# A change to a kernel

A Trainium2 kernel in Tile. Each change is traced through the code before it is run; then its result is given, and at the end why.

## The kernel

This version passes the check below. Parts that the changes do not touch are left out, as marked.

~~~python
from contextlib import ExitStack
import concourse.bass as bass
import concourse.tile as tile
from concourse import mybir
F32 = mybir.dt.float32
F32R = mybir.dt.float32r
BF16 = mybir.dt.bfloat16
I32 = mybir.dt.int32
AF = mybir.ActivationFunctionType
OP = mybir.AluOpType
AX = mybir.AxisListType
ET = mybir.EngineType
ds = bass.ds
PSUM = bass.MemoryType.PSUM
DRAM = bass.MemoryType.DRAM
P = 128
S = 14
D = 256
H = 4
F = 64
ZW = H * (F + 1)
ZR = ZW + H
WX = D + 2 * H + 1
EW = 3 * H // 2 + 1
LN_EPS = 1e-5
BN_EPS = 1e-5
SLOPE = 0.01
NEG = -1000.0
BIG = 1e30
XB_FROM = 8
TB = 4
LEAD = 2
LOOK = 3
RING = 5
YB = 8
SHORT = 7
XTB = 4
FIRST = 384
CH = 512
IN_RANGE = "the value is an id of a node, which the kinds of inputs bound"
def dram_view(ap, offset, dims):
    return bass.AP(tensor=ap.tensor, offset=ap.offset + offset, ap=dims)
def group_starts(nsub):
    return list(range(0, nsub, S)) + [nsub]
def gnn(ctx, tc, io, N, E):
    nc = tc.nc
    NSUB = -(-E // P)
    gs = group_starts(NSUB)
    G = len(gs) - 1
    KT = max(1, sum(t >= NSUB - 24 for t in gs[1:-1]))
    GU = NSUB // S
    GB = min(XB_FROM, G)
    NB = -(-N // P)
    NW = (NB + 1) * P
    SP_ = S * P
    def groups(g):
        return range(gs[g], gs[g + 1])
    def rows(t):
        return min(P, E - t * P)
    const = ctx.enter_context(tc.tile_pool(name="const", bufs=1))
    dram = ctx.enter_context(tc.tile_pool(name="dram", bufs=1, space=DRAM))
    z_tab = dram.tile([N, ZR], F32, name="z_tab")
    ed_tab = dram.tile([NW, EW], F32, name="ed_tab")
    xb_tab = dram.tile([N, D], F32, name="xb_tab")
    hT_tab = dram.tile([D, NW], F32, name="hT_tab")
    pen_tab = dram.tile([G, 3 * (P + 1)], F32, name="pen_tab")
    dl_tab = dram.tile([NSUB, P], BF16, name="dl_tab")
    nc.scalar.preload_act_table_set("natural_log_exp_and_others")
    src_sb = const.tile([P, NSUB], I32, name="src_sb")
    n0 = gs[1]
    nc.sync.dma_start(src_sb[:, :n0], io["src_p"][:, :n0])
    we_sb = const.tile([P, D], F32, name="we_sb")
    nc.scalar.dma_start(we_sb, io["W_edge"])
    be_bc = const.tile([P, D], F32, name="be_bc")
    nc.scalar.dma_start(be_bc, io["b_edge"].rearrange("o d -> (o d)").partition_broadcast(P))
    gf_i = const.tile([P, 2 * G], I32, name="gf_i")
    nc.scalar.dma_start(gf_i, io["gfl"].partition_broadcast(P))
    consts = const.tile([P, 2 * P + 1], F32, name="consts")
# ... lines 79 to 82 left out
    bias3 = const.tile([3, 2, D], BF16, name="bias3")
    def bias_rows(row):
        be3 = row[:1, :3 * D // 2].bitcast(BF16).rearrange("p (c d) -> p c d", c=3)
        br = row[:1, 2 * D:3 * D]
        nc.vector.tensor_copy(be3[:, 0], be_bc[:1])
        nc.vector.tensor_sub(br, be_bc[:1], be3[:, 0])
        nc.vector.tensor_copy(be3[:, 1], br)
        nc.vector.tensor_sub(be3[:, 2], br, be3[:, 1])
        for c in range(3):
            for i in range(2):
                nc.scalar.dma_start(bias3[c:c + 1, i], be3[:, c])
    nil = const.tile([P, 1, 1], F32, name="nil")
    nc.vector.memset(nil, 0.0)
    ones3 = const.tile([3, P], BF16, name="ones3")
    nc.vector.memset(ones3, 1.0)
    gf = const.tile([P, 2 * G], F32, name="gf")
    nc.vector.tensor_copy(gf, gf_i)
    first, last = gf[:, :G], gf[:, G:]
    dloc = const.tile([P, NSUB], F32, name="dloc")
    pen_f = const.tile([P, NSUB + 1], F32, name="pen_f")
    RG = 10
# ... lines 104 to 106 left out
    vio = const.tile([P, 2 * len(parts) + 8], F32, name="vio")
    nc.vector.memset(vio, 0.0)
    def minus_first(out, dst_i, firsts):
        k = firsts.shape[1]
        w = dst_i.shape[1]
        nc.vector.tensor_tensor(out.rearrange("p (g s) -> p g s", g=k), dst_i.rearrange("p (g s) -> p g s", g=k),
                                firsts.unsqueeze(2).to_broadcast([P, k, w // k]), op=OP.subtract)
    def positions(r, pool):
        c0, c1, firsts = parts[r]
        dst_i = pool.tile([P, RG * S], I32, tag="dst_i", name="dst_i")[:, :c1 - c0]
        nc.sync.dma_start(dst_i, io["dst_p"][:, c0:c1])
        yield
        yield
        minus_first(dloc[:, c0:c1], dst_i, firsts)
    def order(r, pool):
        c0, c1, _ = parts[r]
        dst_i = pool.tile([P, RG * S], I32, tag="dst_i", name="dst_i2")[:, :c1 - c0]
        nc.sync.dma_start(dst_i, io["dst_p"][:, c0:c1])
        dnx_i = pool.tile([P, RG * S], I32, tag="dnx_i", name="dnx_i")[:, :c1 - c0]
# ... lines 126 to 128 left out
        lf = pool.tile([P, RG * S], F32, tag="lf", name="lf")[:, :c1 - c0]
# ... lines 130 to 133 left out
    w1_sb = const.tile([P, 2, D], F32, name="w1_sb")
    w2_sb = const.tile([P, 2, D], F32, name="w2_sb")
    cols = const.tile([P, 4, 2], F32, name="cols")
    b1_c, b2_c, ga_c, bt_c = (cols[:, i, :] for i in range(4))
    ope = const.tile([P, 1], F32, name="ope")
    eps_c = const.tile([P, 1], F32, name="eps_c")
    fpart = const.tile([P, G], F32, name="fpart")
    eqn = const.tile([P, G], F32, name="eqn")
    ohlast = const.tile([P, G], F32, name="ohlast")
    negs = const.tile([P, 1], F32, name="negs")
    gout = const.tile([1, G], I32, name="gout")
    oidx = const.tile([P, KT], I32, name="oidx")
    trips = const.tile([1, 1], I32, name="trips")
    nbs = const.tile([P, G], F32, name="nbs")
    rnb = const.tile([P, G], F32, name="rnb")
    keep0 = const.tile([P, G], F32, name="keep0")
    whole0 = const.tile([P, G], F32, name="whole0")
    span_i = const.tile([1, G], I32, name="span_i")
    opem = const.tile([P, G], F32, name="opem")
    g_sum = const.tile([P, 2, G], F32, name="g_sum")
    g_mean = const.tile([P, 2, G], F32, name="g_mean")
    g_sq = const.tile([P, 2, G], F32, name="g_sq")
    wc = const.tile([P, 2, WX], F32, name="wc")
    def load_rest():
        if G > 1:
            nc.sync.dma_start(src_sb[:, n0:], io["src_p"][:, n0:])
        nc.scalar.dma_start(w1_sb, io["W1"].rearrange("(k p) f -> p k f", p=P))
        nc.scalar.dma_start(w2_sb, io["W2"].rearrange("(k p) f -> p k f", p=P))
        nc.scalar.dma_start(cols, io["cols"].rearrange("p (a c) -> p a c", c=2))
        nc.scalar.dma_start(ope, io["eps"].partition_broadcast(P))
# ... lines 164 to 187 left out
    def tables(psum, wk):
# ... lines 189 to 192 left out
        dg = wk.tile([P, G], F32, tag="hw", name="dg")
# ... lines 194 to 203 left out
        vsum = wk.tile([P, 1], F32, tag="vsum", name="vsum")
        nc.vector.tensor_reduce(vsum, vio, axis=AX.X, op=OP.add)
        nc.sync.dma_start(wc[:, :, :D], io["W_h"].rearrange("(k p) f -> p k f", p=P))
        att = wk.tile([P, 2, D], F32, tag="tt", name="att", bufs=1)
# ... lines 208 to 210 left out
        ws = wk.tile([P, D], F32, tag="ag", name="ws")
# ... lines 212 to 217 left out
        ones_m = wk.tile([P, P], F32, tag="mk", name="ones_m")
        nc.vector.memset(ones_m, 1.0 / D)
        nc.vector.memset(wc[:, :, WX - 1:], 1.0 / D)
        pm = psum.tile([P, WX - 1], F32, tag="pt", name="pm")
# ... lines 222 to 226 left out
        pv = psum.tile([1, 1], F32, tag="pt", name="pv")
        nc.tensor.matmul(pv, vsum, ones_m[:, :1], start=True, stop=True)
        yield
        tf = wk.tile([1, 1], F32, tag="vsum", name="tf")
        nc.vector.tensor_scalar(tf, pv, 0.0, None, op0=OP.is_gt)
        nc.vector.tensor_copy(trips, tf)
    def break_columns():
        h = NSUB // 2
        for c0, c1 in ((1, h), (h, NSUB)):
            nc.vector.tensor_tensor(pen_f[:, c0:c1], dloc[:, c0:c1], dloc[:, c0 - 1:c1 - 1], op=OP.not_equal)
            nc.vector.tensor_scalar(pen_f[:, c0:c1], pen_f[:, c0:c1], -BIG, None, op0=OP.mult)
            yield
        nc.vector.memset(pen_f[:, :GU * S].rearrange("p (g s) -> p g s", s=S)[:, :, 0], -BIG)
        for g in range(GU, G):
            nc.vector.memset(pen_f[:, gs[g]:gs[g] + 1], -BIG)
        nc.vector.memset(pen_f[:, NSUB:], -BIG)
    def break_rows(psum, wk):
        gi = wk.tile([P, 2], I32, tag="gi", name="gi", bufs=1)
# ... lines 245 to 248 left out
        fl = wk.tile([P, 2, G], F32, tag="fl", name="fl", bufs=1)
# ... lines 250 to 255 left out
        pr = psum.tile([P, 2, P], F32, tag="pt", name="pr")
# ... lines 257 to 259 left out
        gf2 = wk.tile([P, 2], F32, tag="gf2", name="gf2", bufs=1)
        nc.vector.tensor_copy(gf2, gi)
        fx = wk.tile([P, P + 1], F32, tag="fx", name="fx", bufs=1)
        lx = wk.tile([P, P + 1], F32, tag="lx", name="lx", bufs=1)
# ... lines 264 to 268 left out
        pen = wk.tile([P, 3, P + 1], F32, tag="pen", name="pen", bufs=1)
# ... lines 270 to 275 left out
    def place_rows(t0, psum, wk):
        w = min(P, NSUB - t0)
        pr = psum.tile([P, P], F32, tag="pt", name="pr2")
        nc.tensor.transpose(pr[:w], dloc[:, t0:t0 + w], ident)
        yield
        yield
        pb = wk.tile([P, P], BF16, tag="pb", name="pb")
        nc.scalar.copy(pb[:w], pr[:w])
        nc.sync.dma_start(dl_tab[t0:t0 + w], pb[:w])
    def rsqrt_steps(out, var, tmp):
        nc.scalar.activation(out, var, AF.Ln, bias=eps_c)
        nc.scalar.activation(out, out, AF.Exp, scale=-0.5)
        yield
        nc.vector.tensor_mul(tmp, out, out)
        yield
        nc.vector.scalar_tensor_tensor(tmp, var, LN_EPS, tmp, op0=OP.add, op1=OP.mult)
        yield
        nc.vector.tensor_scalar(tmp, tmp, -0.5, 1.5, op0=OP.mult, op1=OP.add)
        yield
        nc.vector.tensor_mul(out, out, tmp)
    def weave(*steps):
        todo = list(steps)
        while todo:
            todo = [s_ for s_ in todo if next(s_, True) is None]
    def rsqrt(*args):
        weave(rsqrt_steps(*args))
    def split3(out, v, pool):
        r = pool.tile(list(v.shape), F32, tag="split", name="split_r")
        nc.vector.tensor_copy(out[..., 0], v)
        nc.vector.tensor_sub(r, v, out[..., 0])
        nc.vector.tensor_copy(out[..., 1], r)
        nc.vector.tensor_sub(out[..., 2], r, out[..., 1])
    def rows_of(hw, psum, tag):
        p = psum.tile([P, D], F32, tag=tag, name="rows")
        for k in range(2):
            nc.tensor.transpose(p[:, k * P:(k + 1) * P], hw[:, k], ident)
        return p
    def finish(o, ag, h, rstd, pool):
        for _ in finish_steps(o, ag, h, rstd, pool):
            pass
    def finish_steps(o, ag, h, rstd, pool):
        den = ag[:, :, F]
        rd = pool.tile([P, H], F32, tag="rd", name="rd")
# ... lines 319 to 321 left out
        t = pool.tile([P, D], F32, tag="fin", name="fin")
# ... lines 323 to 326 left out
        s6 = pool.tile([P, 6], F32, tag="s6", name="s6")
        mv = pool.tile([P, 2], F32, tag="fmv", name="fmv")
        nc.vector.bn_stats(s6, t)
        nc.vector.bn_aggr(mv, s6)
        rs = pool.tile([P, 2], F32, tag="frs", name="frs")
# ... lines 332 to 338 left out
    tab = stage.enter_context(tc.tile_pool(name="tab", bufs=1))
    h2T = tab.tile([P, 2, NW], F32, name="h2T")
    eap = stage.enter_context(tc.tile_pool(name="eap", bufs=3))
# ... lines 342 to 345 left out
    stat = stage.enter_context(tc.tile_pool(name="stat", bufs=1))
    def mlp(hw, h2_dst, pool, pps, parts_=(None,), room=None):
        w = len(parts_) * P
        p1 = pps.tile([P, 2, w], F32, tag="pt", name="p1")
        r1 = pool.tile([P, 2, w], F32, tag="r1", name="r1", bufs=1)
# ... lines 351 to 360 left out
        p2 = pps.tile([P, 2, w], F32, tag="pt", name="p2")
# ... lines 362 to 373 left out
    def part_stats(g, pool):
        def part(p2):
            mk = pool.tile([P, P], F32, tag="mk", name="mk")
            nc.vector.tensor_scalar(mk, iota_r, nbs[:, g:g + 1], None, op0=OP.is_lt)
            pm = pool.tile([P, 2, P], F32, tag="pmk", name="pmk")
            for m in range(2):
                nc.vector.scalar_tensor_tensor(pm[:, m], p2[:, m], 1.0, mk, op0=OP.mult, op1=OP.mult,
                                               accum_out=g_sum[:, m, g:g + 1])
            nc.vector.tensor_scalar(g_mean[:, :, g], g_sum[:, :, g], rnb[:, g:g + 1], None, op0=OP.mult)
            for m in range(2):
                nc.vector.scalar_tensor_tensor(pm[:, m], mk, g_mean[:, m, g:g + 1], pm[:, m],
                                               op0=OP.mult, op1=OP.subtract)
                nc.scalar.activation(pm[:, m], pm[:, m], AF.Square, accum_out=g_sq[:, m, g:g + 1])
        return part
    def edge_messages(early, width, src_cols, ea, pool, gp, pe):
        xg = gp.tile([P, 2, D], F32, tag="xg", name="xg")
# ... lines 390 to 393 left out
        pt = pe.tile([P, 2, D], F32, tag="pe", name="pt")
# ... lines 395 to 398 left out
        tt = pool.tile([P, 2, D], F32, tag="tt", name="tt")
        nc.vector.tensor_add(tt[:, :width], pt[:, :width], xg[:, :width])
        return tt
    SG = max(0, G - 8)
    SE = G - SG + (SG > 0)
    ST = {}
    def merge(*args):
        for _ in merge_steps(*args):
            pass
# ... lines 408 to 421 left out
    def stats_early(pool, wk):
        for k, w in (("es", SE), ("em", SE), ("eq", SE), ("dif", SE)):
            ST[k] = pool.tile([P, 2, w], F32, name="st_" + k)
        en = ST["en"] = pool.tile([P, SE], F32, name="st_en")
        yield
        if SG > 0:
            rn = pool.tile([P, 1], F32, name="st_rn")
# ... lines 429 to 432 left out
            yield from merge_steps(ST["em"][:, :, 0], ST["eq"][:, :, 0], g_sum[:, :, :SG], g_mean[:, :, :SG], g_sq[:, :, :SG],
                  nbs[:, :SG], rn, wk.tile([P, D], F32, tag="dif", name="dif", bufs=1)[:, :2 * SG].rearrange("p (m g) -> p m g", m=2))
            nc.vector.tensor_scalar(ST["es"][:, :, 0], ST["em"][:, :, 0], en[:, :1], None, op0=OP.mult)
        nc.vector.tensor_copy(en[:, SE - G + SG:], nbs[:, SG:])
    def stats_of_groups(mv, mp):
        mean, var = mv[:, :, 0], mv[:, :, 1]
        for o, i in ((ST["es"], g_sum), (ST["em"], g_mean), (ST["eq"], g_sq)):
            nc.vector.tensor_copy(o[:, :, SE - G + SG:], i[:, :, SG:])
        merge(mean, var, ST["es"], ST["em"], ST["eq"], ST["en"], 1.0 / N, ST["dif"])
        nc.vector.tensor_scalar(var, var, 1.0 / N, 0.0, op0=OP.mult, op1=OP.max)
        nc.vector.tensor_add(mean, mean, b2_c)
    AHEAD = []
    with ExitStack() as st:
        gp = st.enter_context(tc.tile_pool(name="gp", bufs=11))
        ldp = st.enter_context(tc.tile_pool(name="ldp", bufs=1))
        wk = st.enter_context(tc.tile_pool(name="wk", bufs=2))
        hlp = st.enter_context(tc.tile_pool(name="hlp", bufs=6))
        ohp = st.enter_context(tc.tile_pool(name="ohp", bufs=3))
        pe = st.enter_context(tc.tile_pool(name="pe", bufs=4, space=PSUM))
        pg = st.enter_context(tc.tile_pool(name="pg", bufs=3, space=PSUM))
        pps = st.enter_context(tc.tile_pool(name="pps", bufs=1, space=PSUM))
        carried = [None]
        wide = pen_f.shape[1] >= TB * D
        def totals(g, acc, xw, hw):
            ag = wk.tile([P, D], F32, tag="ag", name="ag")
# ... lines 458 to 469 left out
            if g + 1 < G:
                end = nc.values_load(span_i[:1, g:g + 1], engines=[ET.DVE], min_val=0, max_val=P - 1,
                                     skip_runtime_bounds_check_because="the value is clamped")
                new = wk.tile([P, 2], F32, tag="carry", name="carry")
# ... lines 474 to 478 left out
        HW = {}
        room = [0, False]
        def flush(g, acc, xw):
            two = G - G % 2 - 2
            if g < two and g % 2 == 0:
                HW[g + 1] = wk.tile([P, 2, 2 * P], F32, tag="hw", name="hw")
# ... lines 485 to 487 left out
            if hw is None:
                hw = wk.tile([P, 2, P], F32, tag="hw", name="hw1")
# ... lines 490 to 498 left out
        def window(g):
            base = nc.values_load(gf_i[:1, g:g + 1], engines=[ET.SP], min_val=0,
                                  max_val=N - 1, skip_runtime_bounds_check_because=IN_RANGE)
            xw = wk.tile([P, D], F32, tag="xw", name="xw", bufs=3)
            nc.sync.dma_start(xw, io["x"][ds(base, P)])
            return xw
        def first_table():
# ... lines 506 to 511 left out
            for i in range(len(todo) + LEAD):
                if i < len(todo):
# ... lines 514 to 516 left out
                    else:
                        xr = gp.tile([P, TB, D], F32, tag="xr", name="xr", bufs=LEAD + (not wide))
# ... lines 519 to 527 left out
        def pieces(g):
            t0, t1 = gs[g], gs[g + 1]
            ea_t = eap.tile([P, SP_], F32, tag="ea", name="ea_t")
            cuts = [0, 2, 8, t1 - t0] if g == 0 else [0, t1 - t0]
            for c0, c1 in zip(cuts, cuts[1:]):
                if c1 > c0:
                    nc.sync.dma_start(ea_t[:, c0 * P:c1 * P], io["eaT"][:, (t0 + c0) * P:(t0 + c1) * P])
            for t in range(t0, t1):
                EA[t] = ea_t[:, (t - t0) * P:(t - t0 + 1) * P]
        def ahead():
            c0 = AHEAD[-1][1] if AHEAD else 0
            c1 = max([c for c in cuts if c0 <= c <= c0 + SP_ // 2], default=c0)
            if c1 > c0:
                xa = eap.tile([P, SP_], F32, tag="ea", name="ea_x")
                xa = xa[:, :2 * (c1 - c0)].rearrange("p (k n) -> p k n", k=2)
                nc.sync.dma_start(xa, io["xT"].rearrange("(k p) n -> p k n", p=P)[:, :, c0:c1])
                AHEAD.append((c0, c1, xa))
        def hot(g):
            n = gs[g + 1] - gs[g]
            oh = OH[g] = ohp.tile([P, S, P], F32R, tag="oh", name="oh")
# ... lines 548 to 560 left out
        def zeros():
            for c0 in range(0, NW, 640):
                nc.scalar.copy(h2T[:, :, c0:min(c0 + 640, NW)], nil.to_broadcast([P, 2, min(640, NW - c0)]))
                yield
        pairs_ = [(g, j0, min(2, gs[g + 1] - gs[g] - j0)) for g in range(G) for j0 in range(0, gs[g + 1] - gs[g], 2)]
        EA, OH, ACC, XW = {}, {}, {}, {}
        early = stats_early(stat, wk)
        PT, XG, HL = {}, {}, {}
        def fetch(k):
            g, j0, w = pairs_[k]
            XG[k] = gp.tile([P, 2, D], F32, tag="xg", name="xg")
            for i in range(w):
                t = gs[g] + j0 + i
                nc.gpsimd.indirect_dma_start(
                    out=XG[k][:, i, :], out_offset=None, in_=io["x"] if g < GB else xb_tab,
                    in_offset=bass.IndirectOffsetOnAxis(ap=src_sb[:, t:t + 1], axis=0))
        def features(k):
            g, j0, w = pairs_[k]
            pt = PT[k] = pe.tile([P, 2, D], F32, tag="pe", name="pt")
            if g < GB:
                nc.tensor.matmul(pt[:, :w], ones3, bias3[:, :w], start=True, stop=False)
            for i in range(w):
                nc.tensor.matmul(pt[:, i, :], EA.pop(gs[g] + j0 + i), we_sb, start=not g < GB, stop=(not g < GB or i == w - 1))
        def sums(k):
            g, j0, w = pairs_[k]
            nc.vector.tensor_add(PT[k][:, :w], PT[k][:, :w], XG.pop(k)[:, :w])
        def upper(k):
            g, j0, w = pairs_[k]
            HL[k] = hlp.tile([P, 2, 2, D], F32R, tag="hl", name="hl")
            nc.scalar.activation(HL[k][:, :w, 0], PT[k][:, :w], AF.Relu)
        def lower(k):
            g, j0, w = pairs_[k]
            nc.vector.scalar_tensor_tensor(HL[k][:, :w, 1], PT.pop(k)[:, :w], 0.0, HL[k][:, :w, 0].bitcast(F32),
                                           op0=OP.max, op1=OP.subtract)
        def add_up(k):
            g, j0, w = pairs_[k]
            n = gs[g + 1] - gs[g]
            if j0 == 0:
                ACC[g] = pg.tile([P, 2, D], F32, tag="acc", name="acc")
            hl = HL.pop(k)
            for i in range(w):
                nc.tensor.matmul(ACC[g].rearrange("p a d -> p (a d)"), OH[g][:, j0 + i],
                                 hl[:, i].rearrange("p a d -> p (a d)"), start=(j0 + i == 0), stop=(j0 + i == n - 1))
        K = len(pairs_)
        firsts_ = [k for k in range(K) if pairs_[k][1] == 0]
        lasts_ = [k for k in range(K) if k + 1 == K or pairs_[k + 1][1] == 0]
        TG = max(0, min(G - 3, GB + len(parts) + 2))
        with tc.manual_schedule(engines={ET.DVE, ET.PE, ET.Activation, ET.SP}):
            def run(gen):
                for _ in gen:
                    pass
            run(positions(0, ldp))
            pieces(0)
            bias_rows(gp.tile([P, TB * D], F32, tag="xr", name="row", bufs=LEAD + (not wide)))
# ... lines 615 to 627 left out
            def step(queue):
                while queue:
                    if next(queue[0], True) is None:
                        return True
                    queue.pop(0)
                return False
            def drive(k, hurry):
                for a in list(active):
                    if k >= a[0] and (a[2] > 0 or active[0] is a):
                        a[2] = next(a[1], 0)
                        if hurry and a[2] > 0 and k < K:
                            a[2] = next(a[1], 0)
                        if a[2] == 0:
                            active.remove(a)
                        else:
                            a[0] = k + (1 if hurry else abs(a[2]))
                            if a[2] < 0:
                                a[2] = -1
# ... lines 646 to 719 left out
    def middle(h2T, stats, ahead=()):
        with ExitStack() as st:
            mp = st.enter_context(tc.tile_pool(name="mp", bufs=1))
            BB = CH // P
            yp = st.enter_context(tc.tile_pool(name="yp", bufs=2))
            zp = st.enter_context(tc.tile_pool(name="zp", bufs=1))
            sm = st.enter_context(tc.tile_pool(name="sm", bufs=3))
            pz = st.enter_context(tc.tile_pool(name="pz", bufs=4, space=PSUM))
            hT = hT_tab.rearrange("(k p) n -> p k n", p=P)
            mv = mp.tile([P, 2, 2], F32, name="mv")
            mean, var = mv[:, :, 0], mv[:, :, 1]
            rs = mp.tile([P, 2], F32, name="rs")
            tmp = mp.tile([P, 2], F32, name="tmp")
            sc = mp.tile([P, 2], F32, name="sc")
            sh = mp.tile([P, 2], F32, name="sh")
            zero = zp.tile([P, 2, P], F32, name="zero")
            e_all = zp.tile([P, NB, H], F32, name="e_all")
            r_all = zp.tile([P, NB], F32, name="r_all")
            zts = [zp.tile([P, BB, ZR], F32, name=f"zt{i}") for i in range(3)]
            M = {}
            late = [ci for ci, (c0, c1) in enumerate(cs) if not any(a0 <= c0 and c1 <= a1 for a0, a1, _ in ahead)]
            def load(ci):
                c0, c1 = cs[ci]
                xt = yp.tile([P, 2, CH], F32, tag="xt", name="xt", bufs=XTB)
                nc.sync.dma_start(xt[:, :, :c1 - c0], io["xT"].rearrange("(k p) n -> p k n", p=P)[:, :, c0:c1])
                M["xt", ci] = xt[:, :, :c1 - c0]
# ... lines 746 to 749 left out
            def relus(ci, k):
                c0, c1 = cs[ci]
                if k == 0:
                    M["hn", ci] = yp.tile([P, 2, CH], F32, tag="hn", name="hn", bufs=5)
                nc.scalar.activation(M["hn", ci][:, k, :c1 - c0], h2T[:, k, c0:c1], AF.Relu,
                                     bias=sh[:, k:k + 1], scale=sc[:, k:k + 1])
            def add_x(ci):
                c0, c1 = cs[ci]
                hn = M["hn", ci][:, :, :c1 - c0]
                nc.vector.tensor_tensor(hn, hn, M.pop(("xt", ci)), op=OP.add)
                nc.sync.dma_start(hT[:, :, c0:c1], hn)
            def square(ci, k):
                c0, c1 = cs[ci]
                w = c1 - c0
                hn = M["hn", ci]
                if k == 1:
                    M["sq", ci] = yp.tile([P, 2, CH], F32, tag="sq", name="sq")
                    nc.vector.tensor_mul(M["sq", ci][:, 1, :w], hn[:, 1, :w], hn[:, 1, :w])
                else:
                    nc.scalar.activation(M["sq", ci][:, 0, :w], hn[:, 0, :w], AF.Square)
            def add_sq(ci):
                c0, c1 = cs[ci]
                sq = M["sq", ci][:, :, :c1 - c0]
                nc.vector.tensor_add(sq[:, 0], sq[:, 0], sq[:, 1])
            def products(ci):
# ... lines 775 to 777 left out
                for b in range((c1 - c0) // P):
                    if b % 2 == 0:
                        qs.append(pz.tile([P, 2, 4 * P], F32, tag="pz", name="q"))
# ... lines 781 to 786 left out
            def tables_out(ci):
# ... lines 788 to 791 left out
                mm = sm.tile([P, BB, 2], F32, tag="mm", name="mm")
                for q, j, n in two:
                    nc.vector.tensor_copy(mm[:, j:j + n], q[:, :n, WX - 1:WX + 1])
                var = sm.tile([P, BB], F32, tag="var", name="var")
                tm = sm.tile([P, BB], F32, tag="tm", name="tm")
# ... lines 797 to 805 left out
                for q, j, n in two:
# ... lines 807 to 810 left out
                    for b in range(n):
                        nc.scalar.activation(zt[:, j + b, :ZW].rearrange("p (h f) -> p h f", f=F + 1)[:, :, :F],
                                             q[:, b, :D].rearrange("p (h f) -> p h f", f=F), AF.Copy,
                                             scale=rr[:, j + b:j + b + 1])
# ... lines 815 to 819 left out
            def dst_table(b0, b1):
                e7 = zp.tile([P, b1 - b0, EW], F32, name=f"e7_{b0}")
                nc.vector.tensor_copy(e7[:, :, EW - 1], r_all[:, b0:b1])
                split3(e7.bitcast(BF16)[:, :, :3 * H].rearrange("p b (h c) -> p b h c", c=3), e_all[:, b0:b1], zp)
                nc.sync.dma_start(ed_tab[b0 * P:b1 * P].rearrange("(b p) d -> p b d", p=P), e7)
            nch = len(cs)
            half = nch // 2
            def at(f, i, *args):
                if 0 <= i < nch:
                    f(i, *args)
            with tc.manual_schedule(engines={ET.DVE, ET.PE, ET.Activation, ET.SP}):
# ... lines 831 to 838 left out
                for zt in zts:
                    nc.vector.memset(zt[:, :, :ZW].rearrange("p b (h f) -> p b h f", f=F + 1)[:, :, :, F:], 1.0)
                nc.sync.dma_start(hT[:, :, NB * P:], zero)
                nc.sync.dma_start(ed_tab[NB * P:], zero[:, 0, :EW])
                todo = late[XTB:]
                for i in range(nch + 3):
# ... lines 845 to 855 left out
                    if i >= 3:
                        at(add_x, i)
                        at(add_sq, i - 1)
                    if i in late and todo:
                        load(todo.pop(0))
                    if i - 3 == half:
                        dst_table(0, cs[half][1] // P)
                dst_table(cs[half][1] // P, NB)
    rest_ = ExitStack()
    rest_.enter_context(tc.manual_schedule(engines={ET.DVE, ET.PE, ET.Activation, ET.SP}))
    middle(h2T, stats_of_groups, AHEAD)
    stage.close()
    with ExitStack() as st:
        one = st.enter_context(tc.tile_pool(name="one2", bufs=1))
        ring = one.tile([P, RING * S, ZR], F32, name="ring")
        ohp = st.enter_context(tc.tile_pool(name="ohp2", bufs=2))
        wk = st.enter_context(tc.tile_pool(name="wk2", bufs=3))
        yp = st.enter_context(tc.tile_pool(name="yp2", bufs=YB))
        ps = st.enter_context(tc.tile_pool(name="ps2", bufs=1, space=PSUM))
        pa = st.enter_context(tc.tile_pool(name="pa2", bufs=2, space=PSUM))
        exs = ps.tile([P, 2, S * H], F32, name="exs")
        pds = [ps.tile([P, S, H, 3], F32, name=f"pds{i}") for i in range(2)]
        trbk = ps.tile([P, 2 * P + 4 * H], F32, name="trbk")
        niota = one.tile([P, 1], F32, name="niota")
        nc.vector.tensor_scalar(niota, iota_c, -1.0, None, op0=OP.mult)
        downs, ups = [], []
        for i in range(3):
            d_ = one.tile([H, P + 1], F32, name=f"down{i}")
            u_ = one.tile([H, P + 1], F32, name=f"up{i}")
            nc.vector.memset(d_, -BIG)
            nc.vector.memset(u_, -BIG)
            downs.append(d_)
            ups.append(u_)
        T = {"slot": 0}
        def size(g):
            return gs[g + 1] - gs[g]
        def by_edge(v, g):
            return v[:, :H * size(g)].rearrange("p (h s) -> p s h", h=H)
        def by_head(v, g):
            return v[:, :H * size(g)].rearrange("p (h s) -> p h s", h=H)
        def gather(g):
            n = size(g)
            slot = T["slot"] if T["slot"] + n <= RING * S else 0
            T["slot"] = slot + n
            zg = ring[:, slot:slot + n]
            for j, t in enumerate(groups(g)):
                nc.gpsimd.indirect_dma_start(
                    out=zg[:, j, :], out_offset=None, in_=z_tab,
                    in_offset=bass.IndirectOffsetOnAxis(ap=src_sb[:, t:t + 1], axis=0))
            T["zg", g] = zg
        def loads(g):
            n = size(g)
            base = nc.values_load(gf_i[:1, g:g + 1], engines=[ET.SP], min_val=0, max_val=N - 1,
                                  skip_runtime_bounds_check_because=IN_RANGE)
            dlb = ohp.tile([P, SP_], BF16, tag="dlb", name="dlb")
            nc.sync.dma_start(dlb[:, :n * P], dram_view(dl_tab, gs[g] * P, [[0, P], [1, n * P]]))
            edw = wk.tile([P, EW], F32, tag="edw", name="edw", bufs=9)
            nc.sync.dma_start(edw, ed_tab[ds(base, P)])
            T["dlb", g], T["edw", g] = dlb, edw
        def load_pen(g):
            pen = wk.tile([H, 3, P + 1], F32, tag="pen", name="pen")
            nc.sync.dma_start(pen.rearrange("h a p -> h (a p)"),
                              dram_view(pen_tab, g * 3 * (P + 1), [[0, H], [1, 3 * (P + 1)]]))
            T["pen", g] = pen
        def load_h(g):
            base = nc.values_load(gf_i[:1, g:g + 1], engines=[ET.SP], min_val=0, max_val=N - 1,
                                  skip_runtime_bounds_check_because=IN_RANGE)
            hw = wk.tile([P, 2, P], F32, tag="hw", name="hw2")
            nc.sync.dma_start(hw, hT_tab.rearrange("(k p) n -> p k n", p=P)[:, :, ds(base, P)])
            T["hw", g] = hw
        def places(g):
            n = size(g)
            ohT = ohp.tile([P, SP_], BF16, tag="ohT", name="ohT", bufs=3)
            nc.scalar.activation(ohT[:, :n * P], T.pop(("dlb", g))[:, :n * P], AF.Square, bias=niota)
            T["ohT", g] = ohT
            yield
            nc.scalar.activation(ohT[:, :n * P], ohT[:, :n * P], AF.Relu, bias=1.0, scale=-2.0)
        def breaks(g):
            n = size(g)
            brk = wk.tile([P, S * H + 1], F32, tag="brk", name="brk", bufs=5)
            nc.scalar.copy(by_head(brk, g), pen_f[:, gs[g]:gs[g + 1]].unsqueeze(1).to_broadcast([P, H, n]))
            nc.scalar.copy(brk[:, H * n:H * n + 1], negs)
            T["brk", g] = brk
        def dst_parts(g):
            n = size(g)
            pd = T["pd", g] = pds[g % 2]
            ohT = T.pop(("ohT", g))
            for j in range(n):
                if j and j % 2 == 0:
                    yield
                nc.tensor.matmul(pd[:, j].rearrange("p h c -> p (h c)"), ohT[:, j * P:(j + 1) * P],
                                 T["edw", g].bitcast(BF16)[:, :3 * H], start=True, stop=True)
        def onehots(g):
            n = size(g)
            oh = T["oh", g] = ohp.tile([P, S, P], F32, tag="oh", name="oh", bufs=3)
            for i in range(n):
                nc.scalar.activation(oh[:, i], iota_r, AF.Square, bias=dloc[:, gs[g] + i:gs[g] + i + 1], scale=-1.0)
                if i % 4 == 3:
                    yield
            h = (n + 1) // 2
            for c0, c1 in ((0, h), (h, n)):
                if c1 > c0:
                    nc.scalar.activation(oh[:, c0:c1], oh[:, c0:c1], AF.Relu, bias=1.0, scale=-2.0)
                yield
        def scan_on(out, v, g):
            n = H * size(g)
            nc.vector.tensor_tensor_scan(out[:, :n], T["brk", g][:, :n], v[:, :n], -BIG, op0=OP.add, op1=OP.max)
        def scan_back(out, v, g):
            n = H * size(g)
            nc.vector.tensor_tensor_scan(out[:, :n][:, ::-1], T["brk", g][:, 1:n + 1][:, ::-1], v[:, :n][:, ::-1],
                                         -BIG, op0=OP.add, op1=OP.max)
        def logits(g):
            n = H * size(g)
            e = wk.tile([P, S * H], F32, tag="e", name="e")
            v = wk.tile([P, S * H], F32, tag="v", name="v")
            nc.vector.tensor_reduce(by_edge(e, g), T.pop(("pd", g))[:, :size(g)], axis=AX.X, op=OP.add)
            nc.vector.tensor_add(by_edge(e, g), by_edge(e, g), T["zg", g][:, :, ZW:])
            nc.vector.scalar_tensor_tensor(e[:, :n], e[:, :n], SLOPE, e[:, :n], op0=OP.mult, op1=OP.max)
            nc.vector.tensor_scalar(v[:, :n], e[:, :n], 0.0, NEG, op0=OP.is_equal, op1=OP.mult)
            nc.vector.tensor_add(v[:, :n], v[:, :n], e[:, :n])
            run = wk.tile([P, S * H], F32, tag="run", name="run")
            scan_on(run, v, g)
            top = wk.tile([P, S * H], F32, tag="top", name="top")
# ... lines 979 to 983 left out
        def rows_between(g):
            pen, tr = T.pop(("pen", g)), T.pop(("tr", g))
            down, up = downs[g % 3], ups[g % 3]
            nc.vector.tensor_tensor_scan(down[:, 1:], pen[:, 1, :P], tr[:, 0], down[:, :1], op0=OP.add, op1=OP.max)
            nc.vector.tensor_tensor_scan(up[:, :P][:, ::-1], pen[:, 2, :P][:, ::-1], tr[:, 1][:, ::-1], -BIG,
                                         op0=OP.add, op1=OP.max)
            both = wk.tile([H, 2, P], F32, tag="both", name="both")
# ... lines 991 to 999 left out
        def maxima(g):
            n, w = H * size(g), size(g)
            top, bk, v = T.pop(("top", g)), T.pop(("bk", g)), T.pop(("v", g))
            ends = by_head(top, g)[:, :, 0:w:w - 1]
            nc.vector.tensor_tensor(ends, ends, bk.rearrange("p c h -> p h c"), op=OP.max)
            run = wk.tile([P, S * H], F32, tag="run2", name="run2")
            scan_on(run, top, g)
            m = wk.tile([P, S * H], F32, tag="m", name="m")
# ... lines 1008 to 1012 left out
            if g > 0:
                dm = wk.tile([1, H], F32, tag="dm", name="dm")
                nc.vector.tensor_tensor(dm, bk[:1, 0], by_head(m, g)[:1, :, 0], op=OP.subtract)
                nc.scalar.activation(dm, dm, AF.Exp)
                T["dm", g] = dm
            T.pop(("brk", g))
        def weigh(g, j0, w):
            n = size(g)
            if j0 == 0:
                T["acc", g] = pa.tile([P, H, F + 1], F32, tag="acc", name="acc2")
            y = yp.tile([P, 2, H, F + 1], F32, tag="y", name="y")
            nc.vector.tensor_tensor(
                y[:, :w], T["zg", g][:, j0:j0 + w, :ZW].rearrange("p s (h f) -> p s h f", f=F + 1),
                by_edge(T["ex", g], g)[:, j0:j0 + w].unsqueeze(3).to_broadcast([P, w, H, F + 1]), op=OP.mult)
            for i in range(w):
                nc.tensor.matmul(T["acc", g].rearrange("p h f -> p (h f)"), T["oh", g][:, j0 + i, :],
                                 y[:, i].rearrange("p h f -> p (h f)"), start=(j0 + i == 0), stop=(j0 + i == n - 1))
        def leave(g):
            acc = T["acc", g]
            px = rows_of(T.pop(("hw", g)), ps, "px")
            if g > 0:
                pcs = wk.tile([1, ZW], F32, tag="pcs", name="pcs")
                nc.scalar.copy(pcs, T.pop(("pc", g - 1)))
            yield
            if g + 1 < G:
                ag = wk.tile([P, H, F + 1], F32, tag="ag2", name="ag2", bufs=2)
                nc.scalar.copy(ag, acc)
            yield
            if g > 0:
                cr = wk.tile([1, H, F + 1], F32, tag="cr", name="cr")
                if g > 1:
                    nc.vector.scalar_tensor_tensor(pcs, T.pop(("cr", g - 1)).rearrange("p h f -> p (h f)"),
                                                   whole0[:1, g - 1:g], pcs, op0=OP.mult, op1=OP.add)
                nc.vector.tensor_tensor(cr, pcs.rearrange("p (h f) -> p h f", f=F + 1),
                                        T.pop(("dm", g)).unsqueeze(2).to_broadcast([1, H, F + 1]), op=OP.mult)
                nc.vector.tensor_add(acc[:1], acc[:1], cr)
                T["cr", g] = cr
            o = wk.tile([P, D], F32, tag="o", name="o")
            steps = finish_steps(o, T.pop(("acc", g)), px, T.pop(("edw", g))[:, EW - 1:], wk)
            next(steps)
            yield
            if g + 1 < G:
                pc = T["pc", g] = ps.tile([1, ZW], F32, tag="pc", name="pc")
                nc.tensor.matmul(pc, ohlast[:, g:g + 1], ag.rearrange("p h f -> p (h f)"), start=True, stop=True)
            next(steps)
            yield
            for _ in steps:
                pass
            if g + KT < G:
                obase = nc.values_load(gout[:1, g:g + 1], engines=[ET.SP], min_val=0, max_val=N - P,
                                       skip_runtime_bounds_check_because="the value is a minimum with the bound")
                nc.sync.dma_start(io["out"][ds(obase, P)], o)
            else:
                nc.gpsimd.indirect_dma_start(
                    out=io["out"], out_offset=bass.IndirectOffsetOnAxis(ap=oidx[:, g - G + KT:g - G + KT + 1], axis=0), in_=o, in_offset=None,
                    bounds_check=N - 1, oob_is_err=False)
        def pairs(g):
            n = size(g)
            return [(j, min(2, n - j)) for j in range(0, n, 2)]
        turn = max(0, G - SHORT)
        def among(gg):
            return [g for g in gg if 0 <= g < G]
        def summed(i):
            return among([i - 2] if i <= turn else [i - 2, i - 1] if i == turn + 1 else [i - 1])
        def run(gen):
            for _ in gen:
                pass
        def step(queue):
            while queue:
                if next(queue[0], True) is None:
                    return
                queue.pop(0)
        with tc.manual_schedule(engines={ET.DVE, ET.PE, ET.Activation, ET.SP}):
            gather(0)
# ... lines 1087 to 1094 left out
            out = []
            for i in range(G + 2):
                work = summed(i)
                units = [(g, *u) for g in work for u in pairs(g)]
                hots = [onehots(g) for g in summed(i + 1)]
                outs = [leave(g) for g in summed(i - 1) if ("acc", g) in T]
                parts_, spots = iter(()), []
# ... lines 1102 to 1106 left out
                if i < G:
                    load_pen(i)
                for g in work:
                    load_h(g)
                    maxima(g)
                if i + 2 < G:
                    parts_ = dst_parts(i + 2)
                def some(k, parts=True):
                    for _ in range(min(k, len(units))):
                        weigh(*units.pop(0))
                        if parts:
                            next(parts_, None)
                if i == G - 1 and i > turn + 1:
                    some(2)
                    logits(i)
                    step(outs)
                    step(hots)
                    some(2)
                    step(hots)
                    rows_between(i)
                    step(outs)
                    some(1)
                    step(hots)
                    step(outs)
                    while units or hots:
                        some(1)
                        step(hots)
                    step(outs)
                    out = outs
                    continue
                while out:
                    step(out)
                if i + 1 < G:
                    breaks(i + 1)
                step(outs)
                for g in among([i - 1] if i <= turn else []):
                    rows_between(g)
                step(spots)
# ... lines 1145 to 1150 left out
                some(1)
                step(outs)
                step(hots)
                some(1)
                step(hots)
                for g in among([i] if i >= turn else []):
                    rows_between(g)
                step(outs)
                some(1)
                step(hots)
                step(outs)
                some(1)
                step(hots)
                some(1)
                while outs:
                    step(outs)
                while units or hots:
                    some(1)
                    step(hots)
                    if len(work) > 1 and not out and len(units) < 4 and ("acc", work[0]) in T:
                        out = [leave(work[0])]
                    step(out)
                for _ in parts_:
                    pass
    rest_.close()
    def blocks(body):
        with ExitStack() as st:
            one = st.enter_context(tc.tile_pool(name="slow", bufs=1))
            lo_f = one.tile([P, 1], F32, name="lo_f")
            lo_i = one.tile([P, 1], I32, name="lo_i")
            b_f = one.tile([P, 1], F32, name="b_f")
# ... lines 1182 to 1189 left out
    def edge_columns(t, lo_f, pool):
        sc_ = pool.tile([P, 1], I32, tag="s_src", name="s_src")
        dc_ = pool.tile([P, 1], I32, tag="s_dst", name="s_dst")
        nc.sync.dma_start(sc_, io["src_p"][:, ds(t, 1)])
        nc.sync.dma_start(dc_, io["dst_p"][:, ds(t, 1)])
        dl = pool.tile([P, 1], F32, tag="s_dl", name="s_dl")
        nc.vector.tensor_copy(dl, dc_)
        nc.vector.tensor_sub(dl, dl, lo_f)
        oh = pool.tile([P, P], F32, tag="s_oh", name="s_oh")
        nc.vector.tensor_scalar(oh, iota_r, dl, None, op0=OP.is_equal)
        return sc_, oh
    def slow_first(h2T, lo_f, base):
        with ExitStack() as st:
            pool = st.enter_context(tc.tile_pool(name="sl0", bufs=1))
            pps = st.enter_context(tc.tile_pool(name="sl0p", bufs=1, space=PSUM))
            tot = pool.tile([P, D], F32, name="tot")
            nc.vector.memset(tot, 0.0)
            with tc.For_i(0, NSUB, 1) as t:
                sc_, oh = edge_columns(t, lo_f, pool)
                ea1 = pool.tile([P, P], F32, name="ea1")
# ... lines 1210 to 1212 left out
                acc = pps.tile([P, D], F32, name="s_acc")
                nc.tensor.matmul(acc, oh, tt[:, 0], start=True, stop=True)
                nc.vector.tensor_add(tot, tot, acc)
            xw = pool.tile([P, 2, P], F32, name="xw")
            nc.sync.dma_start(xw, io["xT"].rearrange("(k p) n -> p k n", p=P)[:, :, ds(base, P)])
            pT = pps.tile([P, 2, P], F32, tag="pt", name="s_pT")
            for k in range(2):
                nc.tensor.transpose(pT[:, k, :], tot[:, k * P:(k + 1) * P], ident)
            hw = pool.tile([P, 2, P], F32, name="s_hw")
            nc.vector.scalar_tensor_tensor(hw, xw, ope, pT, op0=OP.mult, op1=OP.add)
            for _ in mlp(hw, lambda m, i: h2T[:, m, ds(base, P)], pool, pps):
                pass
    def slow_second(lo_f, base):
        with ExitStack() as st:
            pool = st.enter_context(tc.tile_pool(name="sl1", bufs=1))
            pps = st.enter_context(tc.tile_pool(name="sl1p", bufs=1, space=PSUM))
            fp = pool.tile([P, 1], F32, name="s_fp")
            nc.vector.tensor_add(fp, iota_c, lo_f)
            e7w = pool.tile([P, EW], F32, name="s_edw")
            nc.sync.dma_start(e7w, ed_tab[ds(base, P)])
            edw = e7w.bitcast(BF16)[:, :3 * H]
            hw = pool.tile([P, 2, P], F32, name="s_hw2")
            nc.sync.dma_start(hw, hT_tab.rearrange("(k p) n -> p k n", p=P)[:, :, ds(base, P)])
            sel = pool.tile([H, H, P], F32, name="s_sel")
            nc.vector.tensor_copy(sel, ident[:H, :H].unsqueeze(2).to_broadcast([H, H, P]))
            mw = pool.tile([P, H], F32, name="s_mw")
            nc.vector.memset(mw, -BIG)
            tot = pool.tile([P, H, F + 1], F32, name="s_tot")
            nc.vector.memset(tot, 0.0)
            m3 = pool.tile([P, H, 3], BF16, name="s_m3")
            def logits(t):
                sc_, oh = edge_columns(t, lo_f, pool)
                zg = pool.tile([P, ZR], F32, tag="s_zg", name="s_zg")
                nc.gpsimd.indirect_dma_start(out=zg, out_offset=None, in_=z_tab,
                                             in_offset=bass.IndirectOffsetOnAxis(ap=sc_, axis=0))
                dbc = pool.tile([P, P], I32, tag="s_dbc", name="s_dbc")
                nc.sync.dma_start(dbc, io["dst_row"][ds(t * P, P)].partition_broadcast(P))
                ohT = pool.tile([P, P], BF16, tag="s_ohT", name="s_ohT")
                nc.vector.tensor_scalar(ohT, dbc, fp, None, op0=OP.is_equal)
                pd = pps.tile([P, H, 3], F32, tag="s_pd", name="s_pd")
                nc.tensor.matmul(pd.rearrange("p h c -> p (h c)"), ohT, edw, start=True, stop=True)
                e = pool.tile([P, H], F32, tag="s_e", name="s_e")
                v = pool.tile([P, H], F32, tag="s_v", name="s_v")
# ... lines 1256 to 1261 left out
            with tc.For_i(0, NSUB, 1) as t:
                zg, oh, ohT, v = logits(t)
                pv = pps.tile([H, P], F32, tag="s_pv", name="s_pv")
                nc.tensor.transpose(pv, v, ident)
                vT = pool.tile([H, P], F32, name="s_vT")
                nc.scalar.copy(vT, pv)
                pen = pool.tile([P, P], F32, name="s_pen")
                nc.vector.tensor_scalar(pen, ohT, -1.0, BIG, op0=OP.add, op1=OP.mult)
                pb = pps.tile([P, H, P], F32, name="s_pb")
                for h in range(H):
                    nc.tensor.matmul(pb[:, h, :], sel[:, h, :], vT, start=True, stop=True)
                u = pool.tile([P, H, P], F32, name="s_u")
                nc.vector.tensor_tensor(u, pb, pen.unsqueeze(1).to_broadcast([P, H, P]), op=OP.add)
                mx = pool.tile([P, H], F32, name="s_mx")
# ... lines 1276 to 1278 left out
            with tc.For_i(0, NSUB, 1) as t:
                zg, oh, ohT, v = logits(t)
                pd = pps.tile([P, H, 3], F32, tag="s_pd", name="s_pdm")
                nc.tensor.matmul(pd.rearrange("p h c -> p (h c)"), ohT, m3.rearrange("p h c -> p (h c)"),
                                 start=True, stop=True)
                md = pool.tile([P, H], F32, name="s_md")
# ... lines 1285 to 1288 left out
                y = pool.tile([P, H, F + 1], F32, name="s_y")
                nc.vector.tensor_tensor(y, zg[:, :ZW].rearrange("p (h f) -> p h f", f=F + 1),
                                        v.unsqueeze(2).to_broadcast([P, H, F + 1]), op=OP.mult)
                acc = pps.tile([P, ZW], F32, name="s_acc1")
                nc.tensor.matmul(acc, oh, y.rearrange("p h f -> p (h f)"), start=True, stop=True)
                nc.vector.tensor_add(tot, tot, acc.rearrange("p (h f) -> p h f", f=F + 1))
            o = pool.tile([P, D], F32, name="s_o")
            finish(o, tot, rows_of(hw, pps, "s_px"), e7w[:, EW - 1:], pool)
            nc.sync.dma_start(io["out"][ds(base, P)], o)
    def stats_of_all(h2T):
        def stats(mv, mp):
            cuts = [(c, min(c + 512, N)) for c in range(0, N, 512)]
            st6 = mp.tile([P, 2, len(cuts), 6], F32, name="st6")
            for k in range(2):
                for i, (c0, c1) in enumerate(cuts):
                    nc.vector.bn_stats(st6[:, k, i, :], h2T[:, k, c0:c1])
                nc.vector.bn_aggr(mv[:, k, :], st6[:, k].rearrange("p a b -> p (a b)"))
        return stats
    redo = nc.values_load(trips, min_val=0, max_val=1, skip_runtime_bounds_check_because="it is 0 or 1")
    with tc.For_i(0, redo, 1):
        with tc.tile_pool(name="tab_s", bufs=1) as ts_:
            h2s = ts_.tile([P, 2, NW], F32, name="h2s")
# ... lines 1311 to 1316 left out
def kernel(**inputs):
# ... lines 1318 to 1322 left out
    N, E = x.shape[0], src.shape[0]
    NSUB = -(-E // P)
    starts = group_starts(NSUB)
    EP = NSUB * P
    NW = (-(-N // P) + 1) * P
    def padded(v, n, fill):
        return np.concatenate([v, np.full((n - v.shape[0],), fill, v.dtype)])
    def by_part(v):
        return np.concatenate([v[a * P:b * P].reshape(P, b - a) for a, b in zip(starts, starts[1:])], axis=1)
    def columns(v):
        return v.reshape(2, P).T
# ... lines 1334 to 1364 left out
    io = {k[3:]: nc.dram_tensor(k, v.shape, mybir.dt.from_np(v.dtype), kind="ExternalInput").ap()
          for k, v in arrays.items()}
    io["out"] = nc.dram_tensor("out", (N, D), F32, kind="ExternalOutput").ap()
    for k, s in kernel.debug.items():
        io[k] = nc.dram_tensor("out_" + k, s, F32, kind="ExternalOutput").ap()
# ... lines 1370 to 1373 left out
kernel.debug = {}
~~~

## The check

Each version is built for the chip and then run in the instruction-level simulator with its race detector on. The run must end, and the outputs must be finite and agree with the reference within bounds. A version can fail by a data race, a semaphore race, a deadlock, NaN or inf, wrong values, a read of memory that it has not written, or a refusal by the build. The simulator fills memory that was never written with NaN and refuses most reads of bytes that still belong to an earlier tile. Tile gives a tile its slot at its first write; tiles of one tag take their slots in the order in which the code first writes them, while other ready work may be reordered; a deadlock over slots is found when the kernel is built.

## Change 1, to the kernel above

~~~diff
--- before.py
+++ after.py
@@ -33,7 +33,7 @@
 LOOK = 3
 RING = 5
 YB = 8
-SHORT = 7
+SHORT = 9
 XTB = 4
 FIRST = 384
 CH = 512
@@ -872,9 +872,10 @@
         wk = st.enter_context(tc.tile_pool(name="wk2", bufs=3))
         yp = st.enter_context(tc.tile_pool(name="yp2", bufs=YB))
         ps = st.enter_context(tc.tile_pool(name="ps2", bufs=1, space=PSUM))
-        pa = st.enter_context(tc.tile_pool(name="pa2", bufs=2, space=PSUM))
+        pa = st.enter_context(tc.tile_pool(name="pa2", bufs=3, space=PSUM))
         exs = ps.tile([P, 2, S * H], F32, name="exs")
-        pds = [ps.tile([P, S, H, 3], F32, name=f"pds{i}") for i in range(2)]
+        pds_ = [ps.tile([P, S * H * 3 + ZW], F32, name=f"pds{i}") for i in range(2)]
+        pds = [p_[:, :S * H * 3].rearrange("p (s h c) -> p s h c", h=H, c=3) for p_ in pds_]
         trbk = ps.tile([P, 2 * P + 4 * H], F32, name="trbk")
         niota = one.tile([P, 1], F32, name="niota")
         nc.vector.tensor_scalar(niota, iota_c, -1.0, None, op0=OP.mult)
@@ -1052,7 +1053,7 @@
             next(steps)
             yield
             if g + 1 < G:
-                pc = T["pc", g] = ps.tile([1, ZW], F32, tag="pc", name="pc")
+                pc = T["pc", g] = pds_[(g + 1) % 2][:1, S * H * 3:]
                 nc.tensor.matmul(pc, ohlast[:, g:g + 1], ag.rearrange("p h f -> p (h f)"), start=True, stop=True)
             next(steps)
             yield
@@ -1092,12 +1093,15 @@
             for g in among([2]):
                 run(places(g))
             breaks(0)
-            out = []
+            out, waiting = [], []
             for i in range(G + 2):
                 work = summed(i)
                 units = [(g, *u) for g in work for u in pairs(g)]
                 hots = [onehots(g) for g in summed(i + 1)]
-                outs = [leave(g) for g in summed(i - 1) if ("acc", g) in T]
+                outs = []
+                while waiting and (i > turn or len(waiting) > 1):
+                    outs.append(leave(waiting.pop(0)))
+                waiting += work
                 parts_, spots = iter(()), []
                 if i + 1 < G:
                     gather(i + 1)
@@ -1167,7 +1171,8 @@
                 while units or hots:
                     some(1)
                     step(hots)
-                    if len(work) > 1 and not out and len(units) < 4 and ("acc", work[0]) in T:
+                    if len(work) > 1 and not out and len(units) < 4 and work[0] in waiting:
+                        waiting.remove(work[0])
                         out = [leave(work[0])]
                     step(out)
                 for _ in parts_:
~~~

### Trace

**Step 1. The diff, hunk by hunk.**
- `SHORT` 7 → 9: moves `turn = max(0, G - SHORT)` two groups earlier.
- `pa` bufs 2 → 3: tag "acc" gets a third bank.
- `pds_`: two PSUM tiles of 168 + 260 fp32. `pds` becomes a view of the first 168 columns.
- `pc`: its own tag in `ps` is dropped. It is now partition 0, columns 168 to 427 of `pds_[(g + 1) % 2]`.
- `outs`: now built from a list `waiting`, which holds groups back for one iteration while `i <= turn`.
- The early `out` of `work[0]` now tests and updates `waiting`.

**Step 2. PSUM space.** Does everything fit eight banks? Each new pds row is 428 * 4 = 1712 bytes, below 2048. Pool `ps` has `exs`, two pds, `trbk` and `px`, 5 banks, and `pa` has 3. The total is 8, as before (6 + 2). The view is `(s h c)` with h=4, c=3, so s=14, and `pds[g % 2][:, j]` stays [P, 4, 3]. The pc matmul output has 260 columns within one bank. Space and shapes are settled.

**Step 3. Does sharing a bank damage data or accumulation?** The pc matmul has `start=True`, which by the Trainium skill's PSUM page clears written-bits over the bank in the written quadrant, but not the data. The pd matmuls in that bank are each `start=True, stop=True`, so none relies on a bit set earlier. Columns 0..167 and 168..427 are disjoint. For g=4, pc lies in bank 1. `leave(5)` copies it out in its first segment, `nc.scalar.copy(pcs, T.pop(("pc", g - 1)))`, while pc(5) is in bank 0 and only pc(6) overwrites bank 1. Reads and writes belong to one tile, so accesses by PE, ACT and DVE to the bank are tracked as one tensor's and are ordered. No collision follows from this.

**Step 4. Ordinary iterations of `waiting`.** Assume `turn` is large.
- i=2: work=[0], nothing popped, waiting=[0].
- i=3: length 1, nothing popped, waiting=[0,1].
- i=4: pops 0, outs=[leave(0)], waiting=[1,2].
- i=5: pops 1, waiting=[2,3].

So `leave(g)` runs in iteration g+4, one later than before. At i=5 the accumulators 1, 2 and 3 are live, three for `bufs=3`. acc 4 begins at i=6, after `while outs: step(outs)` has finished leave(1). This fits.

**Step 5. Other tiles that live until `leave`, ordinary iterations.** "hw" (wk, bufs 3): at i, `load_h(i-2)` joins i-3 and i-4, three. "dm" (wk, bufs 3): `maxima(i-2)` joins i-3 and i-4, three. "edw" has 9 slots. The calls that choose its lookahead are in left-out lines, so its exact count is not formed here. Both visible three-slot tags are full but sufficient.

**Step 6. The turn.** At i=turn, waiting on entry is [turn-4, turn-3]. It pops turn-4, then adds turn-2, leaving [turn-3, turn-2]. At i=turn+1 the condition `i > turn` pops both, so outs=[leave(turn-3), leave(turn-2)], still unstarted generators. `summed(turn+1)` gives work=[turn-1, turn].

Take G=20: turn=11. At i=12, outs=[leave(8), leave(9)] and work=[10, 11].

**Step 7. "hw" at the turn.** Before any printed `step(outs)`, the loop is `for g in work: load_h(g); maxima(g)`. hw 8, 9 and 10 fill three slots and hw 11 needs a fourth. Its first write is a DMA on SP, and hw 8 is freed by PE transposes in leave(8)'s first segment. Is that a cycle? SP can stall while PE runs on, and those transposes need hw 8 and px, both already produced by earlier work. By itself this is only a stall.

**Step 8. "dm" at the turn.** Does the same hold for dm? Its first write is on DVE: `nc.vector.tensor_tensor(dm, bk[:1, 0], ..., op=OP.subtract)` in `maxima(g)`. Its last read is also on DVE, in leave's third segment: `nc.vector.tensor_tensor(cr, ..., T.pop(("dm", g)).unsqueeze(2)..., op=OP.mult)`. The tile is `wk.tile([1, H], F32, tag="dm")` without its own bufs, so it has `wk2`'s 3.

At i=12: dm 8 and dm 9 are live, since neither leave has started. `maxima(10)` writes dm 10 into the third slot. `maxima(11)` must write dm 11, which needs the slot of dm 8. dm 8 is released only after the DVE multiply in leave(8), which the code issues later in the same iteration. The loop is under `tc.manual_schedule(engines={ET.DVE, ...})`, so DVE keeps code order. The DVE write of dm 11 waits for a DVE instruction behind it. Nothing on another engine can free it.

**Step 9. Can something escape this?** Before the change, i=turn+1 had only leave(turn-2) outstanding: dm turn-2, turn-1, turn, exactly three. Now there are four. Lines 1102-1106 are partly left out. The hunk shows they begin with `gather(i + 1)`, and the other three are not visible. No printed line steps `outs` there. Also, dm exists only for `g > 0`, so the fault needs turn-3 ≥ 1, that is G ≥ 13. The code building the inputs is left out, so G is not known. The constants `XB_FROM = 8`, `RG = 10` and `SG = max(0, G - 8)` point to graphs with more groups than that. With turn=3, dm 0 does not exist and three slots suffice. With turn=0, every leave comes one iteration later and fits.

**Step 10. Accumulators at the turn.** acc 8, 9 and 10 take three slots, and acc 11 starts after seven units of group 10. leave(8) gets several `step(outs)` calls and `while outs: step(outs)` around those units. Its last acc read comes in its finish steps, partly left out. The visible calls suggest it drains before group 11's first unit: roughly six `some(1)` calls precede the drain. This is not the deciding place.

**Step 11. The early `out`.** `work[0] in waiting` holds for turn-1, and `waiting.remove` prevents a second leave. At i=turn+2 only turn is popped, and `while out: step(out)` finishes the earlier one first. The order of leaves is kept.

**Step 12. Weighing.** The shared pds banks hold. The fault met first is slot exhaustion of tag "dm" at i=turn+1, where a DVE write waits for a later DVE read. It is certain on every schedule for G ≥ 13 and would be found when the kernel is built. The hw stall at the same place is harmless alone. What remains uncertain is G and the three unseen lines. The forecast is a deadlock over slots.

Verdict before the run: it deadlocks (chance of passing: 8 in 100).

### Result

The version deadlocked.

~~~text
DeadlockException: Deadlock detected!
Tile dm_40281 (needed by I-40282, InstTensorTensor from kernel.py::1016) is waiting for a slot of tag 'dm' (without tag= or offset=, a tile's tag is its name) of pool 'wk2' (bufs=3); all of that tag's slots are held by dm_39861, dm_40051, dm_40266.
If the tiles on a line above must be live at the same time, raise bufs= for their tag or give some of them another tag.
  line 1375, in kernel: with tile.TileContext(nc) as tc, ExitStack() as ctx:
~~~

## Trying a fix

Step 8 found this fault. The message's dm_40281, needed by I-40282 from line 1016, is the fourth `dm`, while `wk2` has bufs=3 and dm_39861, dm_40051 and dm_40266 hold every slot. A repair must supply a fourth slot for this tag alone.

~~~diff
--- before.py
+++ after.py
@@ -1013,5 +1013,5 @@
             T["ex", g] = ex
             if g > 0:
-                dm = wk.tile([1, H], F32, tag="dm", name="dm")
+                dm = wk.tile([1, H], F32, tag="dm", name="dm", bufs=4)
                 nc.vector.tensor_tensor(dm, bk[:1, 0], by_head(m, g)[:1, :, 0], op=OP.subtract)
                 nc.scalar.activation(dm, dm, AF.Exp)
~~~

At i=turn+1 `dm` turn-3 to turn are live, exactly four. At turn+2 the two popped leaves have drained, so four slots still suffice. The new slot holds four fp32 per partition, little SBUF. The fourth `hw` waits on SP only for transposes on PE with no later SP work before them. The hidden risk is `acc`: leave(turn-3) must drain before group turn's first unit, and lines 1145 to 1150 are left out. The original drain before it makes passing likely. Chance of passing: 82 in 100.

The patched version passed the check.

The run confirms that a fourth `dm` slot cures the fault, and that `edw`, `hw` and `acc` suffice as they stand for the checked input; the patched version was not run on a chip. No part of the change is given up. The forecast's "must drain" is too strong: it is enough that the last read of `acc` in leave(turn-3), and what stands ahead of it on its engine, does not wait for PE work behind the first write of the new `acc`. Its count there rested on left-out lines. "A repair must supply a fourth slot" is too strong as well: code that issues the multiply of leave(turn-3) ahead of `maxima(turn)` would also end this wait. The tile is `[1, H]`, so its four fp32 values lie on one partition, not on each.

## Why change 1 failed

The message shows the first half of the rule: a tile's first write waits while all slots of its tag are held. The code gives the second half: the wait never ends if the release lies behind that write on an engine kept in code order, as DVE is by `tc.manual_schedule`. The unchanged kernel was protected by `summed(i - 1)`: at the turn only `leave(turn-2)` was outstanding, so three `dm` tiles were live. The patch cures this for the check with `bufs=4`.

On a chip. The build stops while the instructions are being ordered, so no program exists and nothing reaches a chip.

The trace in hindsight. Step 8 decided it, with the right tag, pool, instruction kind and place; step 6 supplied the two unstarted leaves.

Step 7 is false where it says that `px` was already produced by earlier work: the transposes in `rows_of` write `px`, and need only its slot to be free. Step 10's "roughly six `some(1)` calls" is loose: five are printed before `while outs:`, and lines 1145 to 1150 are left out. Step 9 is false, read as in step 4, in "With turn=0, every leave comes one iteration later": leave(0) runs at i=2 under both `summed(i - 1)` and `waiting`.

The result likely settles step 9's doubts: G is at least 13, and the left-out lines did not free the slot. Step 5's `edw` count and step 10's accumulator drain rested on left-out lines; the patched version passed with 9 `edw` slots and 3 for `acc`. It also kept 3 slots for `hw`, which agrees with step 7 that this wait is not a cycle.

To carry over. When a change delays the release of per-group tiles, count each tag's live tiles in the ordinary iterations and in each irregular one, as here where two groups are worked and two leaves are still unstarted, and compare with its `bufs`. Where the count is too high, check whether the releasing access waits for the waiting write, either behind it on one engine under `tc.manual_schedule` or through a chain over several engines. If it does not, the wait is only a stall.
